# A change to a kernel

A Trainium2 kernel in raw Bass. Each change is traced through the code before it is run; then its result is given, and at the end why.

## The inputs

The reference program's inputs, by name, type and shape:

~~~text
L0_attn_x: float32 [4, 1024, 128]
L0_attn_W_in: float32 [256, 128]
L0_attn_W_state: float32 [128, 128]
L0_attn_W_dt: float32 [128, 128]
L0_attn_b_dt: float32 [128]
L0_attn_A_log: float32 [128]
L0_attn_W_C: float32 [128, 128]
L0_attn_D: float32 [128]
L0_attn_W_out: float32 [128, 128]
L0_ffn_gate_w: float32 [128, 8]
L0_ffn_gate_b: float32 [8]
L0_ffn_w1: float32 [8, 128, 512]
L0_ffn_b1: float32 [8, 512]
L0_ffn_w2: float32 [8, 512, 128]
L0_ffn_b2: float32 [8, 128]
L0_ffn_ln_g: float32 [128]
L0_ffn_ln_b: float32 [128]
L1_attn_xw: float32 [128]
L1_attn_rW: float32 [128, 128]
L1_attn_kW: float32 [128, 128]
L1_attn_vW: float32 [128, 128]
L1_attn_gW: float32 [128, 128]
L1_attn_r_la: float32 [64, 128]
L1_attn_r_lb: float32 [128, 64]
L1_attn_r_ll: float32 [128]
L1_attn_k_la: float32 [64, 128]
L1_attn_k_lb: float32 [128, 64]
L1_attn_k_ll: float32 [128]
L1_attn_v_la: float32 [64, 128]
L1_attn_v_lb: float32 [128, 64]
L1_attn_v_ll: float32 [128]
L1_attn_g_la: float32 [64, 128]
L1_attn_g_lb: float32 [128, 64]
L1_attn_g_ll: float32 [128]
L1_attn_d_la: float32 [64, 128]
L1_attn_d_lb: float32 [128, 64]
L1_attn_d_ll: float32 [128]
L1_attn_ln_w: float32 [8]
L1_attn_ln_b: float32 [8]
L1_attn_oW: float32 [128, 128]
L1_attn_init_state: float32 [16, 8, 8]
L1_attn_u: float32 [128]
L1_ffn_wg: float32 [8, 128]
L1_ffn_w1: float32 [8, 256, 128]
L1_ffn_w3: float32 [8, 256, 128]
L1_ffn_w2: float32 [8, 128, 256]
~~~

## The kernel

This version passes the check below. Parts that the changes do not touch are left out, as marked.

~~~python
from contextlib import ExitStack
import concourse.bass as bass
from concourse import mybir
F32 = mybir.dt.float32
F32R = mybir.dt.float32r
I32 = mybir.dt.int32
AX = mybir.AxisListType
ALU = mybir.AluOpType
ACT = mybir.ActivationFunctionType
P = 128
D = 128
NB, SEQ = 4, 1024
TOK = NB * SEQ
TILE = 512
SUB = TILE // P
NT = TOK // TILE
PAIRS = NT // 2
E = 8
FF = 512
FI = 256
WIDE = FF + FF // P
assert 2 * FI == FF
HEADS, HD = 16, 8
LORA = 64
EPS = 1e-5
TEMP = 0.9
DT_MAX = 10.0
RATE_EPS = 1e-4
BIG = 3.0e38
TOP = 2
GROUPS = TOK // P
PARTS_OF = {("gelu",): ((4, 12, 12, 4),), ("swiglu",): ((8, 12, 8, 4),), ("gelu", "swiglu"): ((4, 12, 8, 8), (8, 12, 8, 4))}
PARTS = 4
EARLY = 2
ALL_PARTS = [groups for stages in PARTS_OF.values() for groups in stages]
MOST = max(max(groups) for groups in ALL_PARTS)
BODY = 4
UNROLL = 2
RUN = 4
def tiles_of(groups):
    tiles = [(g * P * TOP + E * (P - 1)) // P for g in groups]
    tiles[-1] += -sum(tiles) % BODY
    return tiles
PLACES = P * max(sum(tiles_of(groups)) for groups in ALL_PARTS)
MOST_TILES = max(max(tiles_of(groups)) for groups in ALL_PARTS)
VECTORS = ["L0_attn_b_dt", "L0_attn_A_log", "L0_attn_D", "L1_attn_xw", "L1_attn_r_ll", "L1_attn_k_ll",
           "L1_attn_v_ll", "L1_attn_g_ll", "L1_attn_d_ll", "L1_attn_u"]
COL = {n: i for i, n in enumerate(VECTORS)}
COL_WG = len(VECTORS)
COL_LNW = COL_WG + E
COL_LNB = COL_LNW + 1
COLS = COL_LNB + 1
SQUARES = ["Wu", "Wgate", "Wstate", "Wdt", "WC", "Wout", "rW", "kW", "vW", "gW", "oW"]
LORAS = "rkvgd"
SQ = {n: i for i, n in enumerate(SQUARES)}
SWAPPED = [3, 4, 2]
LA = {"r": (0, 0), "k": (0, 1), "v": (1, 0), "g": (1, 1), "d": (2, 0)}
class Steps:
    def __init__(self, eng, sem, before, held=None):
        self.eng, self.sem, self.before, self.held, self.n = eng, sem, before, held, 0
    def step(self, ins):
        ins.then_inc(self.sem, 1)
        self.n += 1
    def settle(self):
        self.eng.wait_ge(self.sem, self.before + self.n)
    def settle_apart(self):
        self.settle()
        self.eng.sem_inc(self.held, 1)
class Layer:
    def __init__(self, nc, ctx, name):
        self.nc, self.ctx, self.name, self.sems = nc, ctx, name, []
        ctx.callback(self.clear)
    def sb(self, name, shape, dt=F32):
        return self.ctx.enter_context(self.nc.sbuf_tensor(f"{self.name}_{name}", shape, dt))
    def bank(self, name):
        return self.ctx.enter_context(self.nc.psum_tensor(f"{self.name}_{name}", [P, TILE], F32))
    def sem(self, name):
        self.sems.append(self.nc.alloc_semaphore(name=f"{self.name}_{name}"))
        return self.sems[-1]
    def clear(self):
        self.nc.clear_and_free_semaphores(self.sems)
        self.nc.all_engine_barrier()
def row(ap):
    return ap.rearrange("(a n) -> a n", a=1)
def of_tile(x, t):
    return x[:, bass.ds(t * SUB, SUB), :]
def of_group(x, t, s):
    return x[:, bass.ds(t * SUB + s, 1), :].rearrange("p a d -> p (a d)")
def clear(eng, res, slots_x, p, later):
    tiles = tiles_of(PARTS_OF[("gelu",)][0])
    start = sum(tiles[:p])
    n = tiles[p] if p < PARTS - 1 else PLACES // P - start
    eng.dma_start(slots_x[start * P:(start + n) * P, :].rearrange("(t p) d -> p t d", p=P),
                  res["zeros"][:, :, :].broadcast_to([P, n, D])).then_inc(later[f"slots_zeroed{p}"], 16)
def setup(nc, ins, x, res, ident, slots_x, later):
    with ExitStack() as ctx:
        L = Layer(nc, ctx, "setup")
        first_in = L.sem("first_in")
        small_in = L.sem("small_in")
        block = ctx.enter_context(nc.Block())
        FIRST = PARTS_OF[("gelu",)][0][0]
        SMALL = 16 * 7
        @block.sync
        def _(sp):
            tokens = ins["L0_attn_x"].rearrange("b (g p) d -> p (b g) d", p=P)
            def small(dst, src):
                sp.dma_start(dst, src).then_inc(small_in, 16)
            sp.dma_start(x[:, 0:FIRST, :], tokens[:, 0:FIRST, :]).then_inc(first_in, 16)
            small(ident[:, :], ins["const_ident"])
            small(res["gate0"][:, :], ins["L0_ffn_gate_w"])
            small(res["gate_bias"][:, :], row(ins["L0_ffn_gate_b"]).broadcast_to([P, E]))
            small(res["before"][:, :], ins["const_before"])
            small(res["tile_start"][:, :], ins["const_tile_start"])
            small(res["post_g"][:, :], row(ins["L0_ffn_ln_g"]).broadcast_to([P, D]))
            small(res["post_b"][:, :], row(ins["L0_ffn_ln_b"]).broadcast_to([P, D]))
            sp.wait_ge(first_in, 16)
        @block.gpsimd
        def _(pool):
            pool.memset(res["zeros"][:, :, :], 0.0)
            pool.memset(res["ones"][:, :], 1.0)
            pool.memset(res["replace"][:, :, :], BIG)
            pool.memset(res["neg_half"][:, :], -0.5)
            pool.memset(res["e_temp"][:, :], float(2.718281828459045 ** (1.0 / TEMP)))
            pool.memset(res["eps"][:, :], EPS)
            pool.memset(res["e_one"][:, :], 2.718281828459045)
            pool.wait_ge(small_in, SMALL)
            for n in ("post_g", "post_b"):
                pool.tensor_scalar_mul(res[n][:, :], res[n][:, :], 0.5)
def first_loads(sp, ins, x, res, slots_x, later):
    tokens = ins["L0_attn_x"].rearrange("b (g p) d -> p (b g) d", p=P)
    first = PARTS_OF[("gelu",)][0][0]
    sp.dma_start(x[:, first:, :], tokens[:, first:, :]).then_inc(later["x_in"], 16)
    clear(sp, res, slots_x, 0, later)
    sp.dma_start(res["w1"][:, :, 0:FF], ins["L0_ffn_w1"].rearrange("e d f -> d e f")).then_inc(later["gelu_in"], 16)
    sp.dma_start(res["w1"][:, :, FF:WIDE], ins["b1_columns"]).then_inc(later["gelu_in"], 16)
    clear(sp, res, slots_x, 1, later)
    sp.dma_start(res["w2"][:, :, :], ins["L0_ffn_w2"].rearrange("e (c p) d -> p (e c) d", p=P)).then_inc(later["gelu_in"], 16)
    sp.dma_start(res["bias"][:, :], ins["L0_ffn_b2"].rearrange("(a e) f -> a (e f)", a=1).broadcast_to([P, E * D])).then_inc(later["bias_in"], 16)
QUARTERS = 4
ATTENTION_LOADS = 1 + 1 + 9 + 3 * len(LORAS) + 1 + 2 + len(VECTORS) + 1
def attention_loads(ins, res, block_diag, later):
# ... lines 142 to 144 left out
    def load(dst, src, sem="attention_in"):
        loads.append(lambda eng: eng.dma_start(dst, src).then_inc(later[sem], 16))
    load(block_diag[:, :], ins["const_block"])
    load(raw_sq[:, 0:2, :], ins["L0_attn_W_in"].rearrange("(a p) d -> p a d", p=P))
# ... lines 149 to 152 left out
        pair, half = LA[q]
# ... lines 154 to 170 left out
def attention_weights(nc, L, res, ident, block_diag, attention_in):
    raw_sq, raw_la, raw_lb = (res[n] for n in ("raw_sq", "raw_la", "raw_lb"))
    row_of_j = L.sb("row_of_j", [P, HD])
    t1, t2, t3 = (L.sb(n, [P, 1]) for n in ("t1", "t2", "t3"))
    weight_turned = L.sem("weight_turned")
    weight_copied = L.sem("weight_copied")
    acted, summed = L.sem("acted"), L.sem("summed")
    split, misc = L.sem("split"), L.sem("misc")
    jobs = [(raw_la[0:LORA + COLS, 2, :], res["laT"][:, 2, 0:LORA + COLS], LORA + COLS, P)]
    jobs += [(raw_la[:, k, :], res["laT"][:, k, :], P, P) for k in range(2)]
    jobs += [(raw_lb[:, k, :], res["lbT"][:, k, :], P, P) for k in range(5)]
    jobs += [(raw_sq[:, k, :], res["sqT"][:, k, :], P, P) for k in range(len(SQUARES))]
    a_log = res["cols"][:, COL["L0_attn_A_log"]:COL["L0_attn_A_log"] + 1]
    place = lambda banks, k: banks[k // 4][0:jobs[k][3], (k % 4) * P:(k % 4) * P + jobs[k][2]]
    def transposes(pe, banks):
        assert len(jobs) <= 4 * len(banks)
        pe.wait_ge(attention_in, 16 * ATTENTION_LOADS)
        for k, (src, _dst, rows, _cols) in enumerate(jobs):
            pe.transpose(place(banks, k), src, ident[0:rows, 0:rows]).then_inc(weight_turned, 1)
    def copies(act, banks):
        for k, (_src, dst, _rows, _cols) in enumerate(jobs):
            act.wait_ge(weight_turned, min((k // 4 + 1) * 4, len(jobs)))
            act.copy(dst, place(banks, k)).then_inc(weight_copied, 1)
    def rates(act):
        act.wait_ge(weight_copied, 1)
        act.activation(t1[:, :], a_log, ACT.Abs).then_inc(acted, 1)
        act.wait_ge(acted, 1)
        act.activation(t2[:, :], t1[:, :], ACT.Exp, scale=-1.0).then_inc(acted, 1)
        act.wait_ge(acted, 2)
        act.activation(t3[:, :], t2[:, :], ACT.Ln, bias=1.0).then_inc(acted, 1)
        act.wait_ge(summed, 2)
        act.activation(res["floor"][:, :], res["neg_rate"][:, :], ACT.Exp, scale=DT_MAX).then_inc(acted, 1)
    def spreads(dve):
        dve.wait_ge(attention_in, 16 * ATTENTION_LOADS)
        dve.tensor_reduce(row_of_j[:, :], ident[:, :].rearrange("p (h j) -> p j h", j=HD), AX.X, ALU.add).then_inc(split, 1)
        dve.wait_ge(split, 1)
        for j in range(HD):
            dve.tensor_scalar(res["spread"][:, j, :], block_diag[:, :], row_of_j[:, j:j + 1], None, ALU.mult)
    def negated(dve):
        dve.wait_ge(acted, 3)
        dve.scalar_tensor_tensor(t1[:, :], a_log, 0.0, t3[:, :], ALU.max, ALU.add).then_inc(summed, 1)
        dve.wait_ge(summed, 1)
        dve.tensor_scalar(res["neg_rate"][:, :], t1[:, :], RATE_EPS, -1.0, ALU.add, ALU.mult).then_inc(summed, 1)
    def head_matrices(pool):
        pool.wait_ge(attention_in, 16 * ATTENTION_LOADS)
        pool.memset(res["sel"][:, :, :], 0.0).then_inc(misc, 1)
        pool.wait_ge(misc, 1)
        for j in range(HD):
            pool.tensor_copy(res["sel"][:, j, :].rearrange("p (h j) -> p h j", j=HD)[:, :, j],
                             block_diag[:, :].rearrange("p (h j) -> p h j", j=HD)[:, :, j]).then_inc(misc, 1)
        pool.tensor_scalar_mul(res["head_mean"][:, :], block_diag[:, :], 1.0 / HD).then_inc(misc, 1)
        pool.wait_ge(misc, 2 + HD)
        pool.tensor_tensor(res["head_centre"][:, :], ident[:, :], res["head_mean"][:, :], ALU.subtract).then_inc(misc, 1)
        pool.tensor_tensor(res["sel"][:, :, :], res["sel"][:, :, :],
                           res["head_mean"][:, :].rearrange("p (a d) -> p a d", a=1).broadcast_to([P, HD, P]), ALU.subtract).then_inc(misc, 1)
    return {"transposes": transposes, "copies": copies, "rates": rates, "spreads": spreads, "negated": negated, "head_matrices": head_matrices}
def mixture(nc, name, kinds, x, res, ident, slots_x, slots_y, spare, begun=None, prefetch=(), block_diag=None, out=None, start=None):
    STAGES = range(len(kinds))
    PARTITIONS = PARTS_OF[kinds]
    NPARTS = PARTS * len(kinds)
    ALL = range(NPARTS)
    STAGE = [p // PARTS for p in ALL]
    KIND = [kinds[STAGE[p]] for p in ALL]
    PART_GROUPS = [g for groups in PARTITIONS for g in groups]
    PART_TILES = [t for groups in PARTITIONS for t in tiles_of(groups)]
    GROUP0 = [sum(PART_GROUPS[STAGE[p] * PARTS:p]) for p in ALL]
    COL0 = [STAGE[p] * GROUPS + GROUP0[p] for p in ALL]
    TILE0 = [sum(PART_TILES[:p]) for p in range(NPARTS + 1)]
    SLOT0 = [TILE0[p] - TILE0[STAGE[p] * PARTS] for p in ALL]
    NTILES = TILE0[NPARTS]
    CH = {"gelu": FF // P, "swiglu": FI // P}
    WIDTH = {"gelu": WIDE, "swiglu": FF}
    PREFETCH_FROM = 4
    XT = 3
    QUADS = [g // SUB for g in PART_GROUPS]
    QUAD0 = [sum(QUADS[:p]) for p in range(NPARTS + 1)]
    SET = BODY // 2
    ITERS = NTILES // BODY
    ITER0 = [TILE0[k * PARTS] // BODY for k in STAGES] + [ITERS]
    both, behind = len(kinds) > 1, PARTS
    any_gelu, any_swiglu = "gelu" in kinds, "swiglu" in kinds
    gelu = kinds[0] == "gelu"
    LAG, RING = 2, 4
    BANKS = BODY
    DIGITS = UNROLL * BODY
    assert ITERS * BODY == NTILES and E ** DIGITS <= 2 ** 24 and 2 * SET == BODY and LAG <= SET and LAG + BODY <= DIGITS
    assert all(TILE0[k * PARTS] % BODY == 0 for k in STAGES)
    upto = lambda p: TILE0[p] // BODY
    stage_of_iter = lambda i: max(k for k in STAGES if i >= ITER0[k])
    ROUND = 1.5 * 2 ** 23
    gate_of = {"gelu": res["gate0"][:, :], "swiglu": res["cols"][:, COL_WG:COL_WG + E]}
    base_of = {"gelu": res["e_temp"], "swiglu": res["e_one"]}
    with ExitStack() as ctx:
        L = Layer(nc, ctx, name)
        xn = L.sb("xn", [P, GROUPS, D])
        apart = res["raw_s2"][:, :, :].rearrange("p e f -> p (e f)").rearrange("p (g d) -> p g d", d=D)
        of = lambda t, first, p: t[:, first:first + PART_GROUPS[p], :]
        tokens = [of(xn, GROUP0[p], p) for p in range(PARTS)]
        if both:
            tokens += [of(apart, 0, behind), of(xn, GROUP0[2], behind + 1),
                       of(xn, 0, behind + 2), of(xn, PART_GROUPS[behind + 2], behind + 3)]
        NCOLS = len(kinds) * GROUPS
        st, mv = L.sb("st", [P, NCOLS, 6]), L.sb("mv", [P, NCOLS, 2])
        ve, rstd = L.sb("ve", [P, NCOLS]), L.sb("rstd", [P, NCOLS])
        G = object()
        DRAWER = [0, 1, 2, 3, 1, 2, 1, 3][:NPARTS]
        def shaped(flat, dims):
            names = "abc"[:len(dims)]
            n = 1
            for d in dims:
                n *= d
            if len(dims) == 1:
                return flat[:, 0:n]
            return flat[:, 0:n].rearrange(f"p ({' '.join(names)}) -> p {' '.join(names)}", **dict(zip(names[1:], dims[1:])))
        def by_part(n, shape, drawers, dt=F32, parts=ALL):
            dims = {p: [shape_of(d, p) for d in shape] for p in parts}
            size = {p: shaped_size(dims[p]) for p in parts}
            flat = {d: L.sb(f"{n}{d}", [P, max(size[p] for p in parts if drawers[p] == d)], dt) for d in sorted({drawers[p] for p in parts})}
            return {p: shaped(flat[drawers[p]], dims[p]) for p in parts}
        def shape_of(d, p):
            return PART_GROUPS[p] if d is G else PART_GROUPS[p] + 1 if d == "G+1" else d
        def shaped_size(dims):
            n = 1
            for d in dims:
                n *= d
            return n
# ... lines 297 to 301 left out
        count = each("count", 4, E)
# ... lines 303 to 320 left out
        GELU_PARTS = [p for p in ALL if KIND[p] == "gelu"]
# ... lines 322 to 337 left out
        CW = [g * E for g in PART_GROUPS]
# ... lines 339 to 344 left out
        index_ready, table_ready = L.sem("index_ready"), L.sem("table_ready")
        sent = [L.sem(f"sent{p}") for p in ALL]
        loaded = L.sem("loaded")
        weights_ready = [L.sem(f"weights_ready{j}") for j in range(BODY)]
# ... lines 349 to 353 left out
        out_ready, y_done = L.sem("out_ready"), L.sem("y_done")
        stored = [L.sem(f"stored{k}") for k in range(2)]
        came = [[[L.sem(f"came{p}_{q}_{k}") for k in range(TOP)] for q in range(QUADS[p])] for p in ALL]
        gates_ready = L.sem("gates_ready")
        lower_scaled = L.sem("lower_scaled")
        combined = L.sem("combined")
        stored_out = L.sem("stored_out")
        shifted = L.sem("shifted")
        rested = L.sem("rested")
        var2, rstd2_ready = L.sem("var2"), L.sem("rstd2_ready")
        tokens_in, weights_in, bias_in = (begun[n] if begun else None for n in ("x_in", "gelu_in", "bias_in"))
        later_weights = attention_weights(nc, L, res, ident, block_diag, begun["attention_in"]) if begun else None
        block = ctx.enter_context(nc.Block())
        SENT = [16 * g * TOP for g in PART_GROUPS]
        group = lambda t, p: t[:, COL0[p]:COL0[p] + PART_GROUPS[p]]
        def run(eng, body, beside, breaks=(), prepare=lambda i, needed: None):
            i = 0
            while i < ITERS:
                n = i
                alone = [0, ITERS - 1, *ITER0[1:-1]]
                while n not in alone and n not in beside and (n == i or n not in breaks):
                    n += 1
                if i in breaks:
                    breaks[i]()
                now = kinds[stage_of_iter(i)]
                was = kinds[stage_of_iter(max(i - 1, 0))]
                turns = (n - i) // UNROLL
                if turns > 1:
                    with eng.Fori(0, turns) as k:
                        ready = prepare(k * UNROLL + i, "gelu" in (now, was))
                        for u in range(UNROLL):
                            body(k * UNROLL + (i + u), False, False, {}, (ready, u, (i + u) % 2), now, was)
                    i += turns * UNROLL
                else:
                    body(i, i == 0, i == ITERS - 1, beside.get(i, {}), (prepare(i, "gelu" in (now, was)), 0, i % 2), now, was)
                    i += 1
        @block.sync
        def _(sp):
            table_of = {"gelu": res.get("w1"), "swiglu": res["s13"]}
            used_of = {"gelu": hid_ready, "swiglu": h_ready}
            def load(i, stage):
                at = i - ITER0[stage]
                sp.dma_start(xs[:, bass.ds((i & 1) * BODY, BODY), :],
                             slots_x[bass.ds(at * (BODY * P), BODY * P), :].rearrange("(j p) d -> p j d", p=P)).then_inc(loaded, 16)
            def experts_of(i):
                word = sp.value_load(words[0:1, bass.ds(i, 1)], min_val=0, max_val=E ** DIGITS - 1)
                return [sp.snap((word >> (3 * (LAG + j))) & (E - 1), min_val=0, max_val=E - 1) for j in range(BODY)]
            def fill(j, e, kind):
                sp.dma_start(weights[:, j, 0:WIDTH[kind]], table_of[kind][:, bass.ds(e, 1), :].rearrange("p a f -> p (a f)")).then_inc(weights_ready[j], 16)
            def body(i, stages, needs=None, loads=True):
                now, fills, loading = stages
                experts = experts_of(i + 1)
# ... lines 406 to 455 left out
        def _(pe):
            def turn_tokens(p, q):
                n = QUAD0[p] + q
                pe.wait_ge(xn_ready, n + 1)
                if p >= EARLY:
                    pe.wait_ge(xt_copied, n)
                if p > EARLY and q == 0:
                    pe.wait_ge(index_ready, p)
                for s in range(SUB):
                    last = pe.transpose(early[p][q][:, s * P:(s + 1) * P], tokens[p][:, q * SUB + s, :], ident[:, :])
                last.then_inc(xt_ps, 1)
            def logits(p, q):
                n = QUAD0[p] + q
                pe.wait_ge(xt_copied, QUAD0[p + 1] if counts[p] is side else n + 1)
                for s in range(SUB):
                    g = q * SUB + s
                    last = pe.matmul(counts[p][:, g * E:(g + 1) * E], xT[:, n % XT, s * P:(s + 1) * P], gate_of[KIND[p]], start=True, stop=True)
                last.then_inc(xt_used, 1)
            def count_tokens(p):
                pe.wait_ge(mask_ready, p + 1)
                chosen = mask[p][:, :, :].rearrange("p g e -> p (g e)")
                w = CW[p]
                pe.matmul(counts[p][:, w:2 * w], res["before"][:, :], chosen, start=True, stop=True)
                pe.matmul(counts[p][:, 2 * w:3 * w], res["ones"][:, :], chosen, start=True, stop=True).then_inc(counted, 1)
            def turn_set(k, half, i, odd):
                pe.wait_ge(loaded, i * 16 + 16)
                pe.wait_ge(set_ready, k + 1)
                for j in range(SET):
                    last = pe.transpose(turn[:, j * P:(j + 1) * P], xs[:, odd * BODY + half * SET + j, :], ident[:, :])
                last.then_inc(turned, 1)
            def first_products(s, j, i):
                if j % SET == 0:
                    pe.wait_ge(set_ready, i * 2 + (j // SET + 2))
                pe.wait_ge(weights_ready[j], i * 16 + 16)
                pe.wait_ge(hid_ready, s + 1)
                for c in range(FF // P):
                    last = pe.matmul(hb[j][:, c * P:(c + 1) * P], weights[:, j, c * P:(c + 1) * P], xsT[j // SET][:, j % SET, :],
                                     start=True, stop=True)
                last.then_inc(h_ready, 1)
            def second_products(s, j, e, kind):
                pe.wait_ge(hid_ready, s + (1 + BANKS))
                if j % SET == 0:
                    pe.wait_ge(y_done, s + SET)
                r, o = j % RING, ob[j // SET % 2][:, j % SET * D:(j % SET + 1) * D]
                w2 = res["w2" if kind == "gelu" else "s2"][:, :, :].rearrange("p (e c) d -> p e c d", e=E)
                for c in range(CH[kind]):
                    last = pe.matmul(o, hid[:, r, c * P:(c + 1) * P], w2[:, bass.ds(e, 1), c, :].rearrange("p a d -> p (a d)"),
                                     start=c == 0, stop=c == CH[kind] - 1)
                last.then_inc(out_ready, 1)
            def word_of(i, _needed):
                return pe.value_load(words[0:1, bass.ds(i, 1)], min_val=0, max_val=E ** DIGITS - 1)
# ... lines 507 to 570 left out
        def _(act):
            def copy_set(k, half):
                act.wait_ge(turned, k + 1)
                act.wait_ge(h_ready, k * SET + SET)
                act.copy(xsT[half][:, :, :], turn[:, 0:SET * P].rearrange("p (j d) -> p j d", j=SET)).then_inc(set_ready, 1)
            def nonlinear(s, j, kind):
                act.wait_ge(h_ready, s + 1 + 2 * SET)
                if kind == "gelu":
                    act.wait_ge(out_ready, s + 1)
                    for c in range(CH[kind]):
                        last = act.activation(hid[:, j % RING, c * P:(c + 1) * P], hb[j][:, c * P:(c + 1) * P], ACT.Gelu,
                                              bias=weights[:, j, FF + c:FF + c + 1])
                    last.then_inc(hid_ready, 1)
                else:
                    act.activation(sil[:, j, :], hb[j][:, 0:FI], ACT.Silu).then_inc(sil_ready, 1)
            def store(k, odd, stage):
                act.wait_ge(y_done, k * SET + 3 * SET)
                at = k - ITER0[stage] * (BODY // SET)
                act.dma_start(slots_y[bass.ds(at * (SET * P), SET * P), :].rearrange("(j p) d -> p j d", p=P), ys[odd][:, :, :])\
                   .then_inc(stored[odd], 16)
            def scale_lower(p, q):
                act.wait_ge(gates_ready, p + 1)
                act.wait_ge(came[p][q][0], 16 * SUB)
                for g in range(q * SUB, (q + 1) * SUB):
                    last = act.activation(back[p][0][:, g, :], back[p][0][:, g, :], ACT.Copy, scale=own[p][:, 0, g:g + 1])
                last.then_inc(lower_scaled, 1)
            def copy_tokens(p, q):
                n = QUAD0[p] + q
                act.wait_ge(xt_ps, n + 1)
                act.wait_ge(xt_used, n + 1)
                act.copy(xT[:, n % XT, :], early[p][q][:, :]).then_inc(xt_copied, 1)
# ... lines 602 to 670 left out
        def _(dve):
# ... lines 672 to 686 left out
            def normalise(p):
                dve.wait_ge(rstd_ready, p + 1)
                for q in range(QUADS[p]):
                    for g in range(q * SUB, (q + 1) * SUB):
                        col = COL0[p] + g
                        last = dve.tensor_scalar(tokens[p][:, g, :], x[:, GROUP0[p] + g, :], mv[:, col, 0:1], rstd[:, col:col + 1], ALU.subtract, ALU.mult)
                    last.then_inc(xn_ready, 1)
# ... lines 694 to 794 left out
            def multiply(s, j):
                dve.wait_ge(sil_ready, s + (1 - TILE0[kinds.index("swiglu") * PARTS]))
                dve.wait_ge(out_ready, s + 1)
                dve.tensor_tensor(hid[:, j % RING, 0:FI], sil[:, j, :], hb[j][:, FI:2 * FI], ALU.mult).then_inc(hid_ready, 1)
            def output(k, half, kk, es, kind):
                dve.wait_ge(out_ready, k * SET + SET + RING)
                dve.wait_ge(stored[half], kk * 16 + 16)
                if kind == "gelu":
                    for n in range(SET):
                        y, o = ys[half][:, n, :], ob[half][:, n * D:(n + 1) * D]
                        dve.tensor_tensor(y, o, res["bias"][:, bass.ds(es[n] * D, D)], ALU.add).then_inc(y_done, 1)
                else:
                    dve.tensor_copy(ys[half][:, :, :], ob[half][:, 0:SET * D].rearrange("p (j d) -> p j d", j=SET)).then_inc(y_done, SET)
            def experts_of(i, needed):
                if not needed:
                    return [None] * DIGITS
                word = dve.value_load(words[0:1, bass.ds(i, 1)], min_val=0, max_val=E ** DIGITS - 1)
                return [dve.snap((word >> (3 * d)) & (E - 1), min_val=0, max_val=E - 1) for d in range(DIGITS)]
# ... lines 813 to 825 left out
            def await_table(p):
                dve.wait_ge(table_ready, p + 1)
                dve.sem_inc(held, 1)
            def combine(p, q):
                gs = range(q * SUB, (q + 1) * SUB)
                y = back[p]
                dve.wait_ge(came[p][q][1], 16 * SUB)
                dve.wait_ge(lower_scaled, QUAD0[p] + q + 1)
                for g in gs:
# ... lines 835 to 859 left out
            def finish(p, q):
                if KIND[p] == "swiglu":
                    return
                gs = range(q * SUB, (q + 1) * SUB)
                y = back[p]
                dve.wait_ge(rstd2_ready, QUAD0[p] + q + 1)
                ch.settle()
                dve.wait_ge(shifted, QUAD0[p] + q + 1)
                for g in gs:
                    xg = x[:, GROUP0[p] + g, :]
                    last = dve.scalar_tensor_tensor(xg, y[1][:, g, :], rstd2[p][:, g:g + 1], xg, ALU.mult, ALU.add)
                last.then_inc(combined, 1)
# ... lines 872 to 984 left out
        def _(pool):
            def power(p):
                pool.wait_ge(var_ready, p + 1)
                pool.tensor_tensor(group(rstd, p), group(ve, p), res["neg_half"][:, 0:PART_GROUPS[p]], ALU.pow).then_inc(rstd_ready, 1)
            def gate_power(p):
                pool.wait_ge(diff_ready, p + 1)
                pool.tensor_tensor(e2[p][:, :], base_of[KIND[p]][:, 0:PART_GROUPS[p]], diff[p][:, :], ALU.pow).then_inc(e2_ready, 1)
            rests, shifts = Steps(pool, rested, 0), Steps(pool, shifted, 0)
            def shift():
                xt = x[:, shifts.n * SUB:(shifts.n + 1) * SUB, :]
                shifts.step(pool.tensor_tensor(xt, xt, res["post_b"][:, :].rearrange("p (a d) -> p a d", a=1).broadcast_to([P, SUB, D]), ALU.add))
                shifts.settle()
            def rest(shifting=False):
                if gelu and shifting and shifts.n < GROUPS // SUB:
                    shift()
                    return
                rests.step(pool.tensor_tensor(pause[:, :], res["ones"][:, 0:SUB], res["neg_half"][:, 0:SUB], ALU.add))
                rests.settle()
            def send(p, groups=None):
                pool.wait_ge(index_ready, p + 1)
                if begun:
                    pool.wait_ge(begun[f"slots_zeroed{p}"], 16)
                for g in groups or range(PART_GROUPS[p]):
                    for k in range(TOP):
                        n = g * TOP + k
                        if p and n and n % RUN == 0:
                            rest(shifting=p == PARTS - 1)
                        pool.indirect_dma_start(slots_x[:, :], bass.IndirectOffsetOnAxis(index[p][:, k, g:g + 1], 0),
                                                tokens[p][:, g, :], None).then_inc(sent[p], 16)
            def fetch(p, q, beside_products=True, choices=range(TOP)):
                for k in choices:
                    for g in range(q * SUB, (q + 1) * SUB):
                        if beside_products and g % RUN == 0:
                            rest(shifting=p == 1)
                        pool.indirect_dma_start(back[p][k][:, g, :], None, slots_y[0:(SLOT0[p] + PART_TILES[p]) * P, :],
                                                bass.IndirectOffsetOnAxis(index[p][:, k, g:g + 1], 0)).then_inc(came[p][q][k], 16)
            def final_power(p, q):
                if KIND[p] == "gelu":
                    pool.wait_ge(var2, QUAD0[p] + q + 1)
                    wide = slice(q * SUB, (q + 1) * SUB)
                    pool.tensor_tensor(rstd2[p][:, wide], ve2[p][:, wide], res["neg_half"][:, wide], ALU.pow).then_inc(rstd2_ready, 1)
            def await_sets(sets):
                pool.wait_ge(stored[0], (sets + 1) // 2 * 16 + 16)
                pool.wait_ge(stored[1], sets // 2 * 16 + 16)
            power(0)
            power(1)
            send(0)
            power(2)
            send(1)
            gate_power(0)
            gate_power(1)
            if gelu:
                power(3)
            send(2)
# ... lines 1039 to 1041 left out
            await_sets(-(-TILE0[1] // SET))
            for q in range(QUADS[0]):
                fetch(0, q)
            send(3)
# ... lines 1046 to 1049 left out
            if both:
# ... lines 1051 to 1089 left out
                send(7)
                gate_power(7)
                await_sets(-(-TILE0[6] // SET))
                for q in range(QUADS[5]):
                    fetch(5, q)
                for p in (6, 7):
                    pool.wait_ge(sent[p], SENT[p])
                await_sets(-(-TILE0[7] // SET))
                fetch(6, 0)
                fetch(6, 1, beside_products=False)
                await_sets(NTILES // SET)
                fetch(7, 0, beside_products=False)
                return
            for q in range(QUADS[1]):
                fetch(1, q)
            for p in range(2):
                for q in range(QUADS[p]):
                    final_power(p, q)
            if later_weights:
                later_weights["head_matrices"](pool)
            for p in range(PARTS):
                pool.wait_ge(sent[p], SENT[p])
            await_sets(-(-TILE0[3] // SET))
            for q in range(QUADS[2]):
                fetch(2, q, beside_products=q < QUADS[2] - 1)
            final_power(2, 0)
            pool.wait_ge(combined, QUAD0[1])
            await_sets(NTILES // SET)
            fetch(3, 0, beside_products=False)
            for q in range(1, QUADS[2]):
                final_power(2, q)
            final_power(3, 0)
def state_space(nc, x, res, ident, swiglu_in):
    STEPS_OF_TIME = SEQ // TILE
    PAIRS = [range(b, b + 2) for b in range(0, NB, 2)]
    col = lambda n: res["cols"][:, COL[n]:COL[n] + 1]
    w = lambda n: res["sqT"][:, SQ[n], :]
    with ExitStack() as ctx:
        L = Layer(nc, ctx, "ssm")
        per_batch = lambda n, shape=(P, TILE): [L.sb(f"{n}{b}", list(shape)) for b in range(NB)]
        xn = per_batch("xn", (P, SUB, D))
        xT, u, sg, ab, dt, nbt = (per_batch(n) for n in ("xT", "u", "sg", "ab", "dt", "nbt"))
        shift = per_batch("shift", (P, SUB))
        h = ab
        carry = per_batch("carry", (P, 1))
        per_step = lambda n, *shape: [per_batch(f"{n}{k}_", (P, *shape)) for k in range(STEPS_OF_TIME)]
        st, mv, ve, rstd = per_step("st", SUB, 6), per_step("mv", SUB, 2), per_step("ve", SUB), per_step("rstd", SUB)
        bank_a = [L.bank(f"bank_a{b}") for b in range(NB)]
        bank_b = [L.bank(f"bank_b{b}") for b in range(NB)]
        names = ("var_ready", "rstd_ready", "xn_ready", "xt_ps", "xt_ready", "ug_ready", "u_ready", "tanh_done", "sg_done",
                 "dt_ready", "bt_ready", "abs_done", "exp_done", "ln_done", "max_done", "dt_done", "decay_done",
# ... lines 1141 to 1146 left out
        weights = []
        for half, raw in enumerate(("raw_s1", "raw_s3")):
            for k in range(0, E * FI // P, 4):
                e = slice(k * P // FI, (k + 4) * P // FI)
# ... lines 1151 to 1155 left out
        block = ctx.enter_context(nc.Block())
        @block.tensor
        def _(pe):
            pe.wait_ge(swiglu_in, 16 * 3 * QUARTERS)
            for n, (srcs, _dst) in enumerate(weights):
                if n >= len(banks):
                    pe.wait_ge(weights_copied, n - len(banks) + 1)
                for j, src in enumerate(srcs):
                    last = pe.transpose(banks[n % len(banks)][:, j * P:(j + 1) * P], src, ident[:, :])
                last.then_inc(weights_turned, 1)
            pe.wait_ge(weights_copied, len(weights))
            with pe.Fori(0, STEPS_OF_TIME) as k:
                c = k * NB
# ... lines 1169 to 1173 left out
                for b in range(NB):
                    pe.wait_ge(xt_ready, c + b + 1)
                    pe.matmul(bank_a[b][:, :], w("Wu"), xT[b][:, :], start=True, stop=True)
                    pe.wait_ge(added, c + b + 1)
                    pe.matmul(bank_b[b][:, :], w("Wgate"), xT[b][:, :], start=True, stop=True).then_inc(ug_ready, 1)
                for b in range(NB):
                    pe.wait_ge(u_ready, c + b + 1)
                    pe.matmul(bank_a[b][:, :], w("Wdt"), u[b][:, :], start=True, stop=True).then_inc(dt_ready, 1)
                for b in range(NB):
                    pe.wait_ge(sg_done, c + b + 1)
                    pe.matmul(bank_b[b][:, :], w("Wstate"), u[b][:, :], start=True, stop=True).then_inc(bt_ready, 1)
                for b in range(NB):
                    pe.wait_ge(scan_done, c + b + 1)
                    pe.matmul(bank_a[b][:, :], w("WC"), h[b][:, :], start=True, stop=True).then_inc(y_ready, 1)
                for b in range(NB):
                    pe.wait_ge(z_ready, c + b + 1)
# ... lines 1190 to 1193 left out
        def _(act):
            for n, (_srcs, dst) in enumerate(weights):
                act.wait_ge(weights_turned, n + 1)
                act.copy(dst, banks[n % len(banks)][:, :].rearrange("p (c d) -> p c d", d=dst.shape[-1])).then_inc(weights_copied, 1)
            for k in range(STEPS_OF_TIME):
                c = k * NB
# ... lines 1200 to 1227 left out
        def _(dve):
# ... lines 1229 to 1246 left out
            def normalise(b):
                dve.wait_ge(rstd_ready, b + 1)
                for s in range(SUB):
                    last = dve.tensor_scalar(xn[b][:, s, :], of_group(x, b * STEPS_OF_TIME, s), mv[0][b][:, s, 0:1],
                                             rstd[0][b][:, s:s + 1], ALU.subtract, ALU.mult)
                last.then_inc(xn_ready, 1)
# ... lines 1253 to 1255 left out
            for k in range(STEPS_OF_TIME):
# ... lines 1257 to 1262 left out
                for b in range(NB):
                    dve.wait_ge(dt_ready, c + b + 1)
                    dve.wait_ge(abs_done, c + b + 1)
                    dve.tensor_scalar(dt[b][:, :], bank_a[b][:, :], col("L0_attn_b_dt"), 0.0, ALU.add, ALU.max).then_inc(max_done, 1)
                for b in range(NB):
                    dve.wait_ge(ln_done, c + b + 1)
# ... lines 1269 to 1298 left out
                for b in range(NB):
                    dve.wait_ge(out_ready, c + b + 1)
                    xt = of_tile(x, k + b * STEPS_OF_TIME)
                    dve.tensor_tensor(xt, xt, bank_b[b][:, :].rearrange("p (s d) -> p s d", s=SUB), ALU.add).then_inc(added, 1)
        @block.gpsimd
        def _(pool):
            for k in range(STEPS_OF_TIME):
                for b in range(NB):
                    pool.wait_ge(var_ready, k * NB + b + 1)
                    pool.tensor_tensor(rstd[k][b][:, :], ve[k][b][:, :], res["neg_half"][:, 0:SUB], ALU.pow).then_inc(rstd_ready, 1)
def receptance(nc, x, res, ident, block_diag):
    STEPS_OF_TIME = SEQ // TILE
    col = lambda n: res["cols"][:, COL[n]:COL[n] + 1]
    w = lambda n: res["sqT"][:, SQ[n], :]
    with ExitStack() as ctx:
        L = Layer(nc, ctx, "rwkv")
        per_batch = lambda n, shape=(P, TILE): [L.sb(f"{n}{b}", list(shape)) for b in range(NB)]
        xn = per_batch("xn", (P, SUB, D))
        xT = per_batch("xT", (P, TILE + 1))
        spare = lambda n: [res[n][:, :, :].rearrange("p a b -> p (a b)")[:, b * TILE:(b + 1) * TILE] for b in range(NB)]
        dx, lx = spare("raw_s1"), spare("raw_s3")
        swapped = L.sb("swapped", [P, 2, P])
        own_half = lambda b: slice(b % 2 * LORA, (b % 2 + 1) * LORA)
        la_of = lambda b, k: swapped[:, k, :] if b % 2 else res["laT"][:, k, :]
        def lb_of(b, p):
            pair, half = LA[p]
            rows = slice((half + b) % 2 * LORA, ((half + b) % 2 + 1) * LORA)
            return rows, res["lbT"][rows, SWAPPED[pair] if b % 2 else pair, :]
        tw = per_batch("tw", (P, 3, TILE + 1))
        q = {p: per_batch("q" + p) for p in LORAS}
# ... lines 1329 to 1337 left out
        S = {}
# ... lines 1339 to 1344 left out
        block = ctx.enter_context(nc.Block())
        NP = len(LORAS)
        mid = lambda b: xT[b][:, 1:TILE + 1]
        T = lambda b, k: tw[b][:, k, 0:TILE]
        @block.tensor
        def _(pe):
            pe.wait_ge(S["la_swapped"], 4)
            with pe.Fori(0, STEPS_OF_TIME) as k:
# ... lines 1353 to 1358 left out
                for b in range(NB):
                    pe.wait_ge(S["lx_ready"], c + b + 1)
                    pe.wait_ge(S["added"], c + b + 1)
                    pe.matmul(bank_a[b][:, :], la_of(b, 0), lx[b][:, :], start=True, stop=True).then_inc(S["la_rk"], 1)
                    pe.matmul(bank_b[b][:, :], la_of(b, 1), lx[b][:, :], start=True, stop=True).then_inc(S["la_vg"], 1)
                for b in range(NB):
                    pe.wait_ge(S["tanh_rk"], c + b + 1)
                    pe.matmul(bank_a[b][own_half(b), :], res["laT"][:, 2, 0:LORA], lx[b][:, :], start=True, stop=True).then_inc(S["la_d"], 1)
                def expand(n, p):
                    pair = LA[p][0]
                    for b in range(NB):
                        rows, lb = lb_of(b, p)
                        if n == 0:
                            pe.wait_ge(S["tanh_d"], c + b + 1)
                        else:
                            pe.wait_ge(S["scaled"], k * (NP * NB) + (n - 1) * NB + b + 1)
                        pe.matmul(bank_a[b][:, :], lb, tw[b][rows, pair, 0:TILE], start=True, stop=True)\
                            .then_inc(S["lb_ready"], 1)
                def project(n, p):
                    for b in range(NB):
                        pe.wait_ge(S["xin_ready"], k * (NP * NB) + n * NB + b + 1)
                        if n == 0:
                            pe.wait_ge(S["tanh_vg"], c + b + 1)
                        else:
                            pe.wait_ge(S["copied"], k * (3 * NB) + (n - 1) * NB + b + 1)
                        pe.matmul(bank_b[b][:, :], w(p + "W"), q[p][b][:, :], start=True, stop=True).then_inc(S["proj_ready"], 1)
                for n, p in enumerate(LORAS):
                    expand(n, p)
# ... lines 1387 to 1389 left out
                for b in range(NB):
                    pe.wait_ge(S["xin_ready"], k * (NP * NB) + 4 * NB + b + 1)
                    pe.matmul(bank_a[b][own_half(b), :], res["laT"][:, 2, 0:LORA], q["d"][b][:, :], start=True, stop=True).then_inc(S["la_d2"], 1)
                for b in range(NB):
                    pe.wait_ge(S["tanh_d2"], c + b + 1)
                    pe.wait_ge(S["sg_done"], c + b + 1)
                    rows, lb = lb_of(b, "d")
                    pe.matmul(bank_b[b][:, :], lb, tw[b][rows, 2, 0:TILE], start=True, stop=True).then_inc(S["lb_d2"], 1)
                def bonus_sums():
                    for b in range(NB):
                        pe.wait_ge(S["ruk_done"], c + b + 1)
                        pe.wait_ge(S["exp1"], c + b + 1)
                        pe.matmul(bank_b[b][:, :], block_diag[:, :], lx[b][:, :], start=True, stop=True).then_inc(S["bonus_ps"], 1)
                def values(j):
                    for b in range(NB):
                        if j == 0:
                            pe.wait_ge(S["tanh_d2"], c + b + 1)
                            pe.wait_ge(S["vl_ready"], c + b + 1)
                        else:
                            pe.wait_ge(S["scan_done"], k * (HD * NB) + (j - 1) * NB + b + 1)
                        pe.matmul(bank_a[b][:, :], res["spread"][:, j, :], vh[b][:, :], start=True, stop=False)
                        pe.matmul(bank_a[b][:, :], res["spread"][:, j, :], vl[b][:, :], start=False, stop=True).then_inc(S["ve_ready"], 1)
                def head_sums(j):
                    for b in range(NB):
                        pe.wait_ge(S["m_done"], k * (HD * NB) + j * NB + b + 1)
                        pe.matmul(bank_b[b][:, :], res["sel"][:, j, :], T(b, 2), start=False, stop=j == HD - 1).then_inc(S["sum_done"], 1)
                def bonuses():
                    for b in range(NB):
                        pe.wait_ge(S["bonus_done"], c + b + 1)
                        pe.matmul(bank_b[b][:, :], res["head_centre"][:, :], v[b][:, :], start=True, stop=False)
# ... lines 1420 to 1428 left out
                for b in range(NB):
                    pe.wait_ge(S["squared"], c + b + 1)
                    pe.matmul(bank_a[b][:, :], res["head_mean"][:, :], lx[b][:, :], start=True, stop=True).then_inc(S["var_ps"], 1)
                for b in range(NB):
                    pe.wait_ge(S["o_ready"], c + b + 1)
# ... lines 1434 to 1522 left out
            def normalise(k, b):
                dve.wait_ge(S["rstd_ready"], k * NB + b + 1)
                if k:
                    dve.wait_ge(S["xt_ps"], (k - 1) * NB + b + 1)
                for s in range(SUB):
                    last = dve.tensor_scalar(xn[b][:, s, :], of_group(x, k + b * STEPS_OF_TIME, s), mv[k][b][:, s, 0:1],
                                             rstd[k][b][:, s:s + 1], ALU.subtract, ALU.mult)
                last.then_inc(S["xn_ready"], 1)
# ... lines 1531 to 1544 left out
                def mix(n, p):
                    for b in range(NB):
                        dve.wait_ge(S["lb_ready"], k * (NP * NB) + n * NB + b + 1)
                        dve.scalar_tensor_tensor(q[p][b][:, :], bank_a[b][:, :], col(f"L1_attn_{p}_ll"), dx[b][:, :], ALU.add, ALU.mult)\
                            .then_inc(S["scaled"], 1)
# ... lines 1550 to 1616 left out
def build(nc, ins, out, layers=6):
    with ExitStack() as ctx:
        def sb(name, shape, dt=F32):
            return ctx.enter_context(nc.sbuf_tensor(name, shape, dt))
# ... lines 1621 to 1633 left out
        later = {n: nc.alloc_semaphore(name=n) for n in ("x_in", *(f"slots_zeroed{p}" for p in range(PARTS)), "gelu_in", "bias_in", "attention_in", "swiglu_in")}
        slots_x = nc.dram_tensor("slots_x", (PLACES, D), F32).ap()
        slots_y = nc.dram_tensor("slots_y", (PLACES, D), F32).ap()
        with ExitStack() as raw:
            for n, shape in (("raw_s1", [P, E * FI // P, D]), ("raw_s3", [P, E * FI // P, D]), ("raw_s2", [P, E, FI]),
                             ("s13", [P, E, FF]), ("s2", [P, E * FI // P, D])):
                res[n] = raw.enter_context(nc.sbuf_tensor(n, shape, F32))
# ... lines 1641 to 1643 left out
            with ExitStack() as first:
                for n, shape in (("w1", [P, E, WIDE]), ("w2", [P, E * FF // P, D]), ("bias", [P, E * D])):
                    res[n] = first.enter_context(nc.sbuf_tensor(n, shape, F32))
                raw_only = first.enter_context(ExitStack())
                for n, shape in (("raw_sq", [P, len(SQUARES), P]), ("raw_la", [P, 3, P]), ("raw_lb", [P, 5, P])):
                    res[n] = raw_only.enter_context(nc.sbuf_tensor(n, shape, F32))
# ... lines 1650 to 1663 left out
_INS = ["L0_attn_x", "L0_attn_W_in", "L0_attn_W_state", "L0_attn_W_dt", "L0_attn_b_dt", "L0_attn_A_log", "L0_attn_W_C",
# ... lines 1665 to 1670 left out
def kernel(**inputs):
# ... lines 1672 to 1683 left out
    for n, a in given.items():
        arrays[f"in_{n}"] = a
        aps[n] = nc.dram_tensor(f"in_{n}", a.shape, _mybir.dt.from_np(a.dtype), kind="ExternalInput").ap()
    out = nc.dram_tensor("out_x", (NB, SEQ, D), F32, kind="ExternalOutput").ap()
# ... lines 1688 to 1691 left out
~~~

## The check

Each version is built for the chip and then run in the instruction-level simulator with its race detector on. The run must end, and the outputs must be finite and agree with the reference within bounds. A version can fail by a data race, a semaphore race, a deadlock, NaN or inf, wrong values, a read of memory that it has not written, or a refusal by the build. The simulator fills memory that was never written with NaN and refuses most reads of bytes that still belong to an earlier tile.

## Change 1, to the kernel above

~~~diff
--- before.py
+++ after.py
@@ -67,19 +67,23 @@
         self.settle()
         self.eng.sem_inc(self.held, 1)
 class Layer:
-    def __init__(self, nc, ctx, name):
+    SPLIT = 80
+    def __init__(self, nc, ctx, name, half):
         self.nc, self.ctx, self.name, self.sems = nc, ctx, name, []
+        low = min(nc.free_semaphores)
+        self.numbers = range(low, low + self.SPLIT) if half == 0 else range(low + self.SPLIT, max(nc.free_semaphores) + 1)
         ctx.callback(self.clear)
     def sb(self, name, shape, dt=F32):
         return self.ctx.enter_context(self.nc.sbuf_tensor(f"{self.name}_{name}", shape, dt))
     def bank(self, name):
         return self.ctx.enter_context(self.nc.psum_tensor(f"{self.name}_{name}", [P, TILE], F32))
     def sem(self, name):
-        self.sems.append(self.nc.alloc_semaphore(name=f"{self.name}_{name}"))
+        self.sems.append(self.nc.alloc_semaphore(name=f"{self.name}_{name}", num=self.numbers[len(self.sems)]))
         return self.sems[-1]
     def clear(self):
-        self.nc.clear_and_free_semaphores(self.sems)
-        self.nc.all_engine_barrier()
+        self.nc.sync.sem_clear(self.numbers[0:len(self.sems)])
+        for sem in self.sems:
+            self.nc.release_semaphore(sem)
 def row(ap):
     return ap.rearrange("(a n) -> a n", a=1)
 def of_tile(x, t):
@@ -94,7 +98,7 @@
                   res["zeros"][:, :, :].broadcast_to([P, n, D])).then_inc(later[f"slots_zeroed{p}"], 16)
 def setup(nc, ins, x, res, ident, slots_x, later):
     with ExitStack() as ctx:
-        L = Layer(nc, ctx, "setup")
+        L = Layer(nc, ctx, "setup", 1)
         first_in = L.sem("first_in")
         small_in = L.sem("small_in")
         block = ctx.enter_context(nc.Block())
@@ -223,6 +227,7 @@
         pool.tensor_tensor(res["head_centre"][:, :], ident[:, :], res["head_mean"][:, :], ALU.subtract).then_inc(misc, 1)
         pool.tensor_tensor(res["sel"][:, :, :], res["sel"][:, :, :],
                            res["head_mean"][:, :].rearrange("p (a d) -> p a d", a=1).broadcast_to([P, HD, P]), ALU.subtract).then_inc(misc, 1)
+        pool.wait_ge(misc, 4 + HD)
     return {"transposes": transposes, "copies": copies, "rates": rates, "spreads": spreads, "negated": negated, "head_matrices": head_matrices}
 def mixture(nc, name, kinds, x, res, ident, slots_x, slots_y, spare, begun=None, prefetch=(), block_diag=None, out=None, start=None):
     STAGES = range(len(kinds))
@@ -261,7 +266,7 @@
     gate_of = {"gelu": res["gate0"][:, :], "swiglu": res["cols"][:, COL_WG:COL_WG + E]}
     base_of = {"gelu": res["e_temp"], "swiglu": res["e_one"]}
     with ExitStack() as ctx:
-        L = Layer(nc, ctx, name)
+        L = Layer(nc, ctx, name, 0)
         xn = L.sb("xn", [P, GROUPS, D])
         apart = res["raw_s2"][:, :, :].rearrange("p e f -> p (e f)").rearrange("p (g d) -> p g d", d=D)
         of = lambda t, first, p: t[:, first:first + PART_GROUPS[p], :]
@@ -363,7 +368,7 @@
         var2, rstd2_ready = L.sem("var2"), L.sem("rstd2_ready")
         tokens_in, weights_in, bias_in = (begun[n] if begun else None for n in ("x_in", "gelu_in", "bias_in"))
         later_weights = attention_weights(nc, L, res, ident, block_diag, begun["attention_in"]) if begun else None
-        block = ctx.enter_context(nc.Block())
+        block = ctx.enter_context(nc.Block(no_gpsimd_drain=True))
         SENT = [16 * g * TOP for g in PART_GROUPS]
         group = lambda t, p: t[:, COL0[p]:COL0[p] + PART_GROUPS[p]]
         def run(eng, body, beside, breaks=(), prepare=lambda i, needed: None):
@@ -1125,7 +1130,7 @@
     col = lambda n: res["cols"][:, COL[n]:COL[n] + 1]
     w = lambda n: res["sqT"][:, SQ[n], :]
     with ExitStack() as ctx:
-        L = Layer(nc, ctx, "ssm")
+        L = Layer(nc, ctx, "ssm", 1)
         per_batch = lambda n, shape=(P, TILE): [L.sb(f"{n}{b}", list(shape)) for b in range(NB)]
         xn = per_batch("xn", (P, SUB, D))
         xT, u, sg, ab, dt, nbt = (per_batch(n) for n in ("xT", "u", "sg", "ab", "dt", "nbt"))
@@ -1311,7 +1316,7 @@
     col = lambda n: res["cols"][:, COL[n]:COL[n] + 1]
     w = lambda n: res["sqT"][:, SQ[n], :]
     with ExitStack() as ctx:
-        L = Layer(nc, ctx, "rwkv")
+        L = Layer(nc, ctx, "rwkv", 1)
         per_batch = lambda n, shape=(P, TILE): [L.sb(f"{n}{b}", list(shape)) for b in range(NB)]
         xn = per_batch("xn", (P, SUB, D))
         xT = per_batch("xT", (P, TILE + 1))
~~~

### Trace

1. The diff, hunk by hunk.
 - `Layer` gains `SPLIT = 80` and a `half`. Half 0 takes the 80 numbers from the lowest free one, and half 1 takes everything above them.
 - `sem` asks for `num=self.numbers[len(self.sems)]`.
 - `clear` loses `clear_and_free_semaphores` and `all_engine_barrier`. It now issues one `sync.sem_clear` over the numbers used, then releases them.
 - `setup`, `ssm` and `rwkv` use half 1, and `mixture` uses half 0.
 - `head_matrices` ends with `pool.wait_ge(misc, 4 + HD)`.
 - `mixture` opens its block with `no_gpsimd_drain=True`.
 - No SBUF, PSUM or DRAM tensor changes shape.

2. Exit order. `ctx.callback(self.clear)` is registered first in `Layer.__init__`; tensors and then `nc.Block()` enter later. The stack unwinds in reverse, so the block closes, the tensors are freed and `clear` comes last. The clear stands after the block's closing synchronisation. The old code also put its clear there, and it too needed every wait of the layer to be past by then. What goes is the barrier after the clear.

3. Can a later layer's increment or wait meet this unordered clear? Take `setup` (half 1). SP passes the end of its block and clears base+80 and base+81 (`first_in`, `small_in`). PE, ACT, DVE and Pool may already be in the first mixture, whose numbers start at base+0, so they touch neither. The next user of base+80 is `ssm`. Every engine reaches it through the end of the mixture's block, and SP arrives there only after issuing its clear in program order. The same holds for mixture → ssm → mixture: the clear of base+0.. precedes SP's part in the ssm block, whose end separates it from the second mixture. So one full layer of the other half lies between a clear and its reuse.

4. That needs strict alternation. The calls stand in `build`, where the deciding lines are left out. The printed facts are `layers=6`, and `PARTS_OF` with ("gelu",), ("swiglu",) and ("gelu", "swiglu"). `state_space` turns the swiglu weights, and a joined mixture covers two layers. Gelu 1, ssm 1, joined 2, receptance 1 and swiglu 1 make six, which gives halves 1,0,1,0,1,0 with setup first. This is consistent with the assignment, but the calls themselves are not visible.

5. Does `low` stay the same? `later` holds nine semaphores (x_in, four slots_zeroed, gelu_in, bias_in, attention_in, swiglu_in), allocated before the layers. If they stay held, every layer sees the same minimum, since each releases its own. If they were freed between layers, `low` could move by nine, and half 1 could reach into the top of the old half 0. No printed line frees them. `swiglu_in` is needed by `ssm` at least. This remains an open risk.

6. Is 80 enough? For the joined kinds, groups (4,12,8,8),(8,12,8,4) give quads 1+3+2+2+2+3+2+1 = 16, so `came` takes 32. `sent` takes 8, `weights_ready` 4 and `stored` 2, making 46. The other printed allocations are index_ready, table_ready, loaded, out_ready, y_done, gates_ready, lower_scaled, combined, stored_out, shifted, rested, var2 and rstd2_ready: 13, total 59. Names used but allocated in unprinted lines are xn_ready, xt_copied, xt_ps, xt_used, mask_ready, counted, turned, set_ready, hid_ready, h_ready, sil_ready, var_ready, rstd_ready, diff_ready, e2_ready and held: 16, total 75. Five are left for names not visible. The gelu mixture has `came` 16 and `sent` 4, so 39 with the same 13, plus 6 from `attention_weights` and about 16 more: 61. That fits. Overflow in the joined case would be an index error at build; the printed names do not reach it.

7. Half 1 at the top. The Trainium skill's overview gives 256 hardware semaphores per core. `ssm` and `rwkv` need some dozens each, and the old code allocated them from the same pool. What the builder reserves, and whether the free numbers are contiguous, cannot be seen. Block-internal semaphores, if any, are taken after the layer's printed allocations.

8. The missing Pool drain. Without it, a Pool instruction is known to be finished at the block's end if something waited for its completion increment. `head_matrices`: memset gives misc 1, eight copies make 9, and head_mean makes 10 = 2+HD. Then `head_centre` makes 11 and `sel` makes 12 = 4+HD. The new wait needs both last operations, so `sel` and `head_centre`, read by `rwkv`, have landed. The maximum is exactly 12, so the wait is reachable, and no mix of other increments can satisfy it early.

9. The rest of Pool's printed work. `rest` and `shift` each settle on their own semaphore. `power` raises `rstd_ready`, awaited by `normalise` at p+1 for all parts. `final_power` raises `rstd2_ready`, awaited in `finish` at QUAD0+q+1; the last gelu quad's is the full count. `gate_power` raises `e2_ready`, whose waiter is in an unprinted part (gates); its result must be read there for the gate values. The first transfers into `slots_x` are awaited by `for p in range(PARTS): pool.wait_ge(sent[p], SENT[p])`.

10. The last fetches, `fetch(3, 0, beside_products=False)` or `fetch(7, 0, ...)`, raise `came`. ACT waits 16*SUB = 64 on `came[p][q][0]`, and `combine` waits 64 on `came[p][q][1]`. Four groups of 16 make 64, so these are full counts. By the Trainium skill's DMA page only the full increment shows that all data landed; each semaphore here serves four transfers and is awaited at their total. No gather can still write `back` or raise `came` when SP clears. Index tiles read by descriptor generation are finished with too.

11. Does removing the later barrier expose memory? The next layer reuses freed SBUF, but the separation at the block's end comes before any of it. `setup` keeps a default block, so its unawaited memsets and the `post_g`/`post_b` multiplications, which carry no increments, still have the drain. `ssm` and `rwkv` also keep it. The final layer's clear has nothing after it that reuses numbers.

12. The clear is on SP instead. SP's DMA increments into layer semaphores (`loaded`, `weights_ready`) have to be complete by then. Their printed consumers wait `i * 16 + 16`, and the SP loop's tail is unprinted. The old clear had the same need, and the old barrier came after it, so this ordering is not weakened.

13. Weighing. No printed line gives a failure certain on every schedule. The riskiest new access is SP's unordered clear running beside the next layer. It is closed by the disjoint `numbers` ranges and by the next block's end before reuse. Second is Pool's undrained tail, closed by `pool.wait_ge(misc, 4 + HD)` and the full `came` and `sent` waits. What remains is a semaphore race if the halves do not alternate or `low` shifts, or a build error if the joined mixture exceeds 80. The forecast is a pass.

Verdict before the run: it passes the check (chance of passing: 77 in 100).

### Result

The version failed with a semaphore race.

~~~text
SemaphoreRace: Pool (I-8122) drains, which waits for semaphore $125  to reach 384, the software DGE's count for the DMAs it queued on it, but the semaphore is at 0 after being decremented or cleared by SP (I-7490) without a dma_reset: on hardware Pool is still waiting (dma_reset the semaphore before clearing it).
~~~

## Trying a fix

Pool's drain at I-8122 still expects 384 on semaphore $125, because its software DGE counted the DMAs queued there. SP's I-7490 has zeroed it without a dma_reset. The arithmetic fits a `sent` semaphore of a twelve-group part: `SENT` is 16 * 12 * 2 = 384. Pool itself waited for that total, so the transfers had landed, but no reset told the DGE to forget its count. Change 1 replaced `clear_and_free_semaphores` by `sync.sem_clear`, and a later Pool drain, likely at the end of the default `ssm` block, then looks for the vanished count. A repair must reset that count before zeroing. The former call, which passed with the same DMAs, likely does both in order. `Layer.clear` serves every layer, so `came` is mended there too. The barrier stays removed.

~~~diff
--- before.py
+++ after.py
@@ -82,7 +82,5 @@
         return self.sems[-1]
     def clear(self):
-        self.nc.sync.sem_clear(self.numbers[0:len(self.sems)])
-        for sem in self.sems:
-            self.nc.release_semaphore(sem)
+        self.nc.clear_and_free_semaphores(self.sems)
 def row(ap):
     return ap.rearrange("(a n) -> a n", a=1)
~~~

The restored call should reset the DGE's counts before clearing, so the later Pool drain no longer expects 384. The halves keep a running clear away from the next layer's numbers, and the intervening block end separates it from their reuse. The call also frees, so the loop of releases goes. Risks are an unprinted ordering need between the call and the undrained Pool, or an increment that no engine awaited. A pass is likely. Chance of passing: 77 in 100.

The patched version passed the check.

The pass confirms that the builder's clear suffices with `no_gpsimd_drain=True` and without the barrier after it; the patched version was not run on a chip. That the call resets the count before zeroing stays likely, since its body is not printed. The patch cures the fault and gives up the plain clear on SP; which engine the builder's call clears on is not printed. That $125 is a `sent` semaphore and that the drain ends the `ssm` block are inferred, and the calls in `build` that set the order of the halves are left out. The halves and the added `misc` wait stay. No other printed place needs mending.

## Why change 1 failed

The deciding rule comes from the simulator's message: the software DGE keeps its own count for a semaphore that its DMAs increment, and that count must be reset before the semaphore is cleared. A wait that sees the transfers land leaves the count in place.

Before the change, the builder's own clear, and likely the default drain at the mixture's end, stood here. By the message, Pool would still be waiting on hardware; that was not run.

The trace in hindsight. Step 11 held the decisive fact and let it go: "`ssm` and `rwkv` also keep it". It treated a Pool drain as a wait for that block's own work. It never asked which earlier DMAs the drain still counts.

Steps 8 to 10 checked that data had landed, and step 10's total of 64 is right. Landing was not the question. Step 3 tested a clear only against waits and increments written in the code, and left out the implicit wait inside a later drain.

Step 12, "The old clear had the same need", compared ordering alone and missed that the two clears are different calls, a replacement that step 1 had noted. Step 13 then called Pool's undrained tail closed by the `misc`, `came` and `sent` waits, which leave the DGE's count standing, and left a semaphore race only to halves that do not alternate or a `low` that shifts. The patched version keeps the halves and passes, so neither was this fault.

The question to ask of the replaced call was what else it did besides zeroing. Setting it beside `.then_inc(sent[p], 16)` and the default block in `state_space` raises the question whether a Pool count outlives the clear of its semaphore, which the message confirms. The semaphore totals in step 6 have no part in this failure.

To carry over. When a change replaces the builder's semaphore clear with a plain one, check each semaphore that Pool-issued DMAs increment for a `dma_reset` before the clear. A later Pool drain can still wait for the old count, even where the transfers have landed and been awaited.
